# A change to a kernel

A Trainium2 kernel in Tile for eight cores. Each change is traced through the code before it is run; then its result is given, and at the end why.

## The inputs

From the reference program:

~~~python
kernel_name = 'mk_seq_preln_d1_jaxref_r4_1d669d'
~~~

The reference program's inputs, by name, type and shape, before any split over the cores:

~~~text
L0_attn_x: bfloat16 [8, 1024, 256]
L0_attn_ln_g: bfloat16 [256]
L0_attn_ln_b: bfloat16 [256]
L0_attn_W_in: bfloat16 [256, 1024]
L0_attn_conv_w: bfloat16 [512, 1, 4]
L0_attn_conv_b: bfloat16 [512]
L0_attn_W_xproj: bfloat16 [512, 96]
L0_attn_W_dt: bfloat16 [64, 512]
L0_attn_b_dt: bfloat16 [512]
L0_attn_A_log: bfloat16 [512, 16]
L0_attn_D_param: bfloat16 [512]
L0_attn_W_out: bfloat16 [512, 256]
L0_ffn_Wg: bfloat16 [256, 8]
L0_ffn_bg: bfloat16 [8]
L0_ffn_W1: bfloat16 [8, 256, 512]
L0_ffn_b1: bfloat16 [8, 512]
L0_ffn_W2: bfloat16 [8, 512, 256]
L0_ffn_b2: bfloat16 [8, 256]
L0_ffn_gamma: bfloat16 [256]
L0_ffn_beta: bfloat16 [256]
~~~

## The kernel

This version passes the check below.

~~~python
import contextlib
from concourse import mybir
from concourse.masks import make_identity
F = mybir.ActivationFunctionType
A = mybir.AluOpType
BF = mybir.dt.bfloat16
F32 = mybir.dt.float32
ET = mybir.EngineType
TCS = [256, 256, 256, 128, 128]
NCH = len(TCS)
OFF = [sum(TCS[:i]) for i in range(NCH)]
NTS = [t // 128 for t in TCS]
SPU = [512 // t for t in TCS]
UPK = [16 // k for k in SPU]
NUS = [4 * k for k in UPK]
QUICK = [False, False, False, True, True]
GU = [sum(NUS[:i]) for i in range(NCH + 1)]
NST = 16
SEQ = 1024
EPS = 1e-5
def input_shard_spec():
    return {"L0_attn_x": (("core_a", "core_b", "hbm"), None, None)}
def kernel(tc, ins, outs):
    nc = tc.nc
    V, S, P, T = nc.vector, nc.scalar, nc.gpsimd, nc.tensor
    out = outs[0]
    p = {k.replace("L0_", ""): v for k, v in ins.items()}
    x = p["attn_x"]
    events = []
    def at(t, f, *a):
        events.append((t, len(events), f, a))
    with contextlib.ExitStack() as es:
        cst = es.enter_context(tc.sbuf_pool(name="cst", bufs=1))
        sb = es.enter_context(tc.sbuf_pool(name="sb", bufs=2))
        ps = es.enter_context(tc.psum_pool(name="ps", bufs=1))
        def mm():
            return ps.tile([128, 512], F32, name="mm", tag="m", bufs=6)
        xt = cst.tile([128, 8, 256], BF, name="xt")
        xv = x[0, :, :].rearrange("(b q) d -> q b d", q=128)
        Win = cst.tile([128, 2, 1024], BF, name="Win")
        winv = p["attn_W_in"][:, :].rearrange("(k q) n -> q k n", q=128)
        rows = cst.tile([16, 128], BF, name="rows")
        cwr = sb.tile([1, 2048], BF, name="cwr", tag="dg", bufs=4)
        nk = cst.tile([128, 512], BF, name="nk")
        V.memset(nk[:], -1.0 / 256)
        nc.sync.dma_start(out=xt[:, 0:2, :], in_=xv[:, 0:2, :])
        nc.scalar.dma_start(out=Win[:, :, 0:512], in_=winv[:, :, 0:512])
        nc.sync.dma_start(out=cwr[:], in_=p["attn_conv_w"][:, :, :].rearrange("a b c -> b (a c)"))
        r0 = 0
        rowidx = {}
        for nm, ap, eng in (("g", p["attn_ln_g"], nc.sync), ("b", p["attn_ln_b"], nc.sync), ("cb", p["attn_conv_b"], nc.scalar), ("bdt", p["attn_b_dt"], nc.sync), ("D", p["attn_D_param"], nc.sync)):
            k = ap.shape[0] // 128
            eng.dma_start(out=rows[r0:r0 + k, :], in_=ap[:].rearrange("(k q) -> k q", q=128))
            rowidx[nm] = r0
            r0 += k
        nc.scalar.dma_start(out=Win[:, :, 512:], in_=winv[:, :, 512:])
        Alog = cst.tile([128, 4, NST], BF, name="Alog")
        nc.gpsimd.dma_start(out=Alog[:], in_=p["attn_A_log"][:, :].rearrange("(k q) n -> q k n", q=128))
        Wxp = cst.tile([128, 4, 96], BF, name="Wxp")
        nc.sync.dma_start(out=Wxp[:], in_=p["attn_W_xproj"][:, :].rearrange("(k q) n -> q k n", q=128))
        Wdt = cst.tile([64, 512], BF, name="Wdt")
        nc.sync.dma_start(out=Wdt[:], in_=p["attn_W_dt"][:, :])
        nc.sync.dma_start(out=xt[:, 2:8, :], in_=xv[:, 2:8, :])
        I = cst.tile([128, 128], BF, name="I")
        I2 = cst.tile([128, 128, 2], BF, name="I2")
        ones = cst.tile([1, 128], BF, name="ones")
        mhalf = cst.tile([128, 16], F32, name="mhalf")
        neg = cst.tile([128, 128], BF, name="neg")
        sel = cst.tile([32, 32], BF, name="sel")
        sel1 = cst.tile([8, 8, 128], BF, name="sel1")
        vec = cst.tile([128, 16], F32, name="vec")
        cws = sb.tile([128, 4, 512], BF, name="cws", tag="Cb", bufs=4)
        dD = cst.tile([128, 4, 128], BF, name="dD")
        Wc = [cst.tile([128, 2, 512], BF, name=f"Wc{k}") for k in range(4)]
        u = cst.tile([128, 4, SEQ], BF, name="u")
        z = cst.tile([128, 4, SEQ], BF, name="z")
        dl = cst.tile([128, 4, SEQ], BF, name="dl")
        hT = cst.tile([128, 2, 4 + SEQ], BF, name="hT")
        xr = cst.tile([128, 8, 256], BF, name="xr")
        h = cst.tile([128, 8, 256], BF, name="h")
        Bt = cst.tile([128, 8, 16], BF, name="Bt")
        Aneg = cst.tile([128, 4, NST], F32, name="Aneg")
        bs = cst.tile([128, 8, 6], F32, name="bs")
        mv = cst.tile([128, 8, 2], F32, name="mv")
        q = cst.tile([128, 2, 8], F32, name="q")
        qk = cst.tile([128, 4, 8], F32, name="qk")
        cdram = nc.dram_tensor("cdram", [NST, SEQ], BF)
        st = [dict() for _ in range(NCH)]
        W = {}
        def col(nm, i):
            return vec[:, rowidx[nm] + i:rowidx[nm] + i + 1]
        def consts0():
            V.memset(mhalf[:], -0.5)
            P.memset(neg[:], -1.0)
            V.memset(ones[:], 1.0)
            V.memset(hT[:, :, 0:4], 0.0)
            make_identity(nc, I[:])
        at(-5.0, consts0)
        def warm(n):
            pt = ps.tile([128, 512], F32, name="acc", tag="acc", bufs=1)
            for i in range(n):
                T.matmul(pt[:], lhsT=nk[:, 0:128], rhs=nk[:], start=True, stop=True)
        def vecs():
            pr = mm()
            T.matmul(pr[:, 0:16], lhsT=rows[:, :], rhs=I[:16, :16], start=True, stop=True)
            V.tensor_copy(vec[:], pr[:, 0:16])
        def cwp(k):
            pt = mm()
            T.matmul(pt[:], lhsT=ones[:], rhs=cwr[:].rearrange("o (c k) -> o k c", k=4)[:, k, :], start=True, stop=True)
            S.activation(cws[:, k, :], pt[:], F.Copy)
        def wcmul(i):
            k, kt = i // 2, i % 2
            (P if i in (3, 5) else V).tensor_tensor(Wc[k][:, kt, :], Win[:, kt, 0:512], cws[:, k, :], A.mult)
        def late_loads(after0):
            def ld(name, shape, src):
                after = W.get("after", after0)
                t = cst.tile(shape, BF, name=name)
                i = nc.sync.dma_start(out=t[:], in_=src)
                tc.add_manual_dep(i.ins, after.ins.name, mybir.DependencyInfo(mybir.DependencyClass.Sync, mybir.DependencyReason.DATA), reason="late load")
                W[name] = t
            ld("b1", [32, 128], p["ffn_b1"][:, :].rearrange("e (a f) -> (e a) f", f=128))
            ld("Wout", [128, 4, 256], p["attn_W_out"][:, :].rearrange("(k q) n -> q k n", q=128))
            ld("Wg", [128, 2, 8], p["ffn_Wg"][:, :].rearrange("(k q) n -> q k n", q=128))
            ld("b2", [8, 256], p["ffn_b2"][:, :])
            ld("gam", [128, 256], p["ffn_gamma"][:].rearrange("(a d) -> a d", a=1).broadcast_to([128, 256]))
            ld("bet", [128, 256], p["ffn_beta"][:].rearrange("(a d) -> a d", a=1).broadcast_to([128, 256]))
            ld("bg", [1, 8], p["ffn_bg"][:].rearrange("(a d) -> a d", a=1))
            ld("W1", [128, 8, 2, 512], p["ffn_W1"][:, :, :].rearrange("e (k q) f -> q e k f", q=128))
            W["ld"] = ld
        def lateconst():
            V.tensor_copy(I2[:], I[:].rearrange("q (t o) -> q t o", o=1).broadcast_to([128, 128, 2]))
            P.tensor_scalar(sel[:], I[0:32, 0:32], 1.0 / 256, None, A.mult)
            P.tensor_copy(sel1[:], I[0:8, 0:8].rearrange("q (e o) -> q e o", o=1).broadcast_to([8, 8, 128]))
        def lateconst2():
            for k in range(4):
                P.tensor_scalar(dD[:, k, :], I[:], col("D", k), None, A.mult)
        def w1fold(lo, hi):
            if lo == 0:
                cell["fold"] = mm()
                T.matmul(cell["fold"][:, 0:32], lhsT=W["b1"][:, :], rhs=sel[:], start=True, stop=False, skip_group_check=True)
            for j in range(4 * lo, 4 * hi):
                for kt in range(2):
                    T.matmul(cell["fold"][:, j:j + 1], lhsT=W["W1"][:, j // 4, kt, j % 4 * 128:(j % 4 + 1) * 128], rhs=nk[:, 0:1], start=False, stop=j == 31 and kt == 1, skip_group_check=True)
        def w1fold2():
            v = cst.tile([128, 32], BF, name="fv")
            S.activation(v[:], cell["fold"][:, 0:32], F.Copy)
            cell["fv"] = v
        def w1fold2b():
            pt = mm()
            T.matmul(pt[:32, 0:128], lhsT=cell["fv"][:], rhs=I[:], start=True, stop=True)
            cell["fold2"] = pt
        def w1fold3():
            vt = cst.tile([32, 128], BF, name="fvt")
            S.activation(vt[:], cell["fold2"][:32, 0:128], F.Copy)
            cell["vd"] = nc.dram_tensor("vdram", [32, 128], BF)
            nc.sync.dma_start(out=cell["vd"][:, :], in_=vt[:])
        def w1fold4(e):
            nc.gpsimd.dma_start(out=W["W1"][:, e, :, :], in_=cell["vd"][4 * e:4 * e + 4, :].rearrange("(p o a) f -> p o (a f)", p=1, o=1).broadcast_to([128, 2, 512]), accum_op=A.add)
        def pstat(lo, hi):
            for b in range(lo, hi):
                V.bn_stats(bs[:, b, :], xt[:, b, :])
            for b in range(lo, hi):
                V.bn_aggr(mv[:, b, :], bs[:, b, :])
            V.tensor_scalar(q[:, 0, lo:hi], mv[:, lo:hi, 1], 1.0 + EPS, EPS * EPS, A.mult, A.add)
        def ppow(lo, hi):
            P.tensor_tensor(q[:, 0, lo:hi], q[:, 0, lo:hi], mhalf[:, :hi - lo], A.pow)
        def pq1(lo, hi):
            V.tensor_scalar(q[:, 1, lo:hi], mv[:, lo:hi, 1], EPS, None, A.add)
        def pq1p(lo, hi):
            P.tensor_tensor(q[:, 1, lo:hi], q[:, 1, lo:hi], mhalf[:, :hi - lo], A.pow)
        def pq1b(lo, hi):
            V.tensor_scalar(qk[:, 1, lo:hi], q[:, 1, lo:hi], 1.0, None, A.add)
            V.scalar_tensor_tensor(qk[:, 2, lo:hi], mv[:, lo:hi, 0], -1.0, q[:, 1, lo:hi], A.mult, A.mult)
        def ph(lo, hi):
            V.scalar_tensor_tensor(qk[:, 0, lo:hi], mv[:, lo:hi, 0], -1.0, q[:, 0, lo:hi], A.mult, A.mult)
            for b in range(lo, hi):
                i = V.tensor_scalar(h[:, b, :], xt[:, b, :], q[:, 0, b:b + 1], qk[:, 0, b:b + 1], A.mult, A.add)
            return i
        def pxr(lo, hi):
            for b in range(lo, hi):
                P.tensor_scalar(xr[:, b, :], xt[:, b, :], qk[:, 1, b:b + 1], qk[:, 2, b:b + 1], A.mult, A.add)
        def phT(c, cell):
            pt = mm()
            for k in range(2):
                for b in range(2):
                    T.matmul(pt[:, k * 256 + b * 128:k * 256 + (b + 1) * 128], lhsT=h[:, 2 * c + b, k * 128:(k + 1) * 128], rhs=I[:], start=True, stop=True)
            cell["hT", c] = pt
        def phT2(c, cell):
            for k in range(2):
                if c == 0 and k == 1:
                    S.activation(hT[:, k, 4:260], cell["hT", c][:, 256:512], F.Identity, scale=col("g", k), bias=col("b", k))
                    continue
                V.tensor_scalar(hT[:, k, 4 + c * 256:260 + c * 256], cell["hT", c][:, k * 256:(k + 1) * 256], col("g", k), col("b", k), A.mult, A.add)
        def pu(c, kp, cell):
            pt = mm()
            t0 = c * 256
            for kk in range(2):
                k = 2 * kp + kk
                i = 0
                for tap in range(4):
                    for kt in range(2):
                        T.matmul(pt[:, kk * 256:(kk + 1) * 256], lhsT=Wc[tap][:, kt, k * 128:(k + 1) * 128], rhs=hT[:, kt, 1 + tap + t0:257 + tap + t0], start=i == 0, stop=i == 7)
                        i += 1
            cell["u", c, kp] = pt
        def pu2(c, kp, cell, func):
            for kk in range(2):
                k = 2 * kp + kk
                S.activation(u[:, k, c * 256:(c + 1) * 256], cell["u", c, kp][:, kk * 256:(kk + 1) * 256], func, bias=col("cb", k))
        def pz(c, kp, cell):
            pt = mm()
            for kk in range(2):
                k = 2 * kp + kk
                for kt in range(2):
                    T.matmul(pt[:, kk * 256:(kk + 1) * 256], lhsT=Win[:, kt, 512 + k * 128:512 + (k + 1) * 128], rhs=hT[:, kt, 4 + c * 256:260 + c * 256], start=kt == 0, stop=kt == 1)
            cell["z", c, kp] = pt
        def pz2(c, kp, cell, func):
            S.activation(z[:, 2 * kp:2 * kp + 2, c * 256:(c + 1) * 256], cell["z", c, kp][:].rearrange("q (k t) -> q k t", k=2), func)
        def pdbc(c, cell):
            ts = slice(c * 256, (c + 1) * 256)
            pt = mm()
            for k in range(4):
                T.matmul(pt[:96, :256], lhsT=Wxp[:, k, :], rhs=u[:, k, ts], start=k == 0, stop=k == 3)
            pb = pt[:, 256:288]
            for b in range(2):
                for k in range(4):
                    T.matmul(pb[:, b * 16:(b + 1) * 16], lhsT=u[:, k, c * 256 + b * 128:c * 256 + (b + 1) * 128], rhs=Wxp[:, k, 64:80], start=k == 0, stop=k == 3)
            cell["dbc", c], cell["pB", c] = pt, pb
        def pdbc2(c, cell):
            ts = slice(c * 256, (c + 1) * 256)
            dbc = sb.tile([96, 256], BF, name="dbc")
            V.tensor_copy(dbc[:], cell["dbc", c][:96, :256])
            V.tensor_copy(Bt[:, 2 * c:2 * c + 2, :], cell["pB", c][:, :32].rearrange("q (b n) -> q b n", n=16))
            cell["dbcs", c] = dbc
            nc.sync.dma_start(out=cdram[:, ts], in_=dbc[80:96, :])
        def pdt(c, kp, cell):
            pt = mm()
            for kk in range(2):
                k = 2 * kp + kk
                T.matmul(pt[:, kk * 256:(kk + 1) * 256], lhsT=Wdt[:, k * 128:(k + 1) * 128], rhs=cell["dbcs", c][0:64, :], start=True, stop=True)
            cell["dt", c, kp] = pt
        def pdt2(c, kp, cell, func):
            for kk in range(2):
                k = 2 * kp + kk
                S.activation(dl[:, k, c * 256:(c + 1) * 256], cell["dt", c, kp][:, kk * 256:(kk + 1) * 256], func, bias=col("bdt", k))
        def aneg():
            S.activation(Aneg[:], Alog[:], F.Exp)
        def aneg2():
            V.tensor_scalar(Aneg[:], Aneg[:], -1.0, None, A.mult)
        def q0(c):
            d = st[c]
            o, n = OFF[c], TCS[c]
            d["du"] = sb.tile([128, 4, 256], BF, name="du", bufs=1)
            d["duT"] = sb.tile([128, 2, 512], BF, name="duT")
            V.tensor_tensor(d["du"][:, :, :n], dl[:, :, o:o + n], u[:, :, o:o + n], A.mult)
        def qT(c, b):
            d = st[c]
            pt = mm()
            for k in range(4):
                T.matmul(pt[:, k * 128:(k + 1) * 128], lhsT=d["du"][:, k, b * 128:(b + 1) * 128], rhs=I[:], start=True, stop=True)
            d["pT", b] = pt
        def qT2(c, b):
            if c == 0 and b == 0:
                V.tensor_copy(st[c]["duT"][:, b, :], st[c]["pT", b][:])
            else:
                S.activation(st[c]["duT"][:, b, :], st[c]["pT", b][:], F.Copy)
        def qg(c, b, lo=0, hi=8):
            if lo == 0:
                st[c].setdefault("dg", {})[b] = sb.tile([128, 8, 128, 2], BF, name="dg", tag="dg", bufs=4)
            V.tensor_tensor(
                st[c]["dg"][b][:, lo:hi], I2[:].rearrange("q t (o l) -> q o t l", o=1).broadcast_to([128, hi - lo, 128, 2]),
                Bt[:, OFF[c] // 128 + b, 2 * lo:2 * hi].rearrange("q (h o l) -> q h o l", o=1, l=2).broadcast_to([128, hi - lo, 128, 2]), A.mult)
        def qa0(c):
            a0 = sb.tile([128, 4, NST], F32, name="a0")
            V.tensor_tensor(a0[:], Aneg[:], dl[:, :, OFF[c]:OFF[c] + 1].broadcast_to([128, 4, NST]), A.mult)
            st[c]["a0"] = a0
        def qa1(c):
            S.activation(st[c]["a0"][:], st[c]["a0"][:], F.Exp)
        def qC(c):
            n = TCS[c]
            w = 2048 // n
            st[c]["Cb"] = []
            for j in range(16 // w):
                t = sb.tile([128, 2048], BF, name="Cb", tag="Cb", bufs=4)
                W["after"] = nc.sync.dma_start(out=t[:].rearrange("q (n t) -> q n t", t=n), in_=cdram[w * j:w * j + w, OFF[c]:OFF[c] + n].rearrange("(a n) t -> a n t", a=1).broadcast_to([128, w, n]))
                st[c]["Cb"].append(t)
            if c == 0:
                W["ld"]("W2", [128, 8, 4, 256], p["ffn_W2"][:, :, :].rearrange("e (k q) f -> q e k f", q=128))
        NR = 12
        def un(c, i):
            return i // UPK[c], SPU[c] * (i % UPK[c])
        def sbegin(c):
            d = st[c]
            d["carry"] = sb.tile([128, 4, NST], BF, name="carry")
            d["yz"] = sb.tile([128, 4, 256], BF, name="yz")
            if c == 0:
                pairs = [cst.tile([128, 1024], BF, name=f"rg{i}") for i in range(NR // 2)]
                W["ring"] = [pairs[i // 2][:, i % 2 * 512:i % 2 * 512 + 512] for i in range(NR)]
                for t in pairs:
                    V.memset(t[:].rearrange("q (n t) -> q n t", n=4)[:, :, 0:1], 0.0)
                fl = [xt[:].rearrange("q b d -> q (b d)")[:, i * 1024:(i + 1) * 1024] for i in range(2)]
                fl += [w[:].rearrange("q k c -> q (k c)") for w in Wc] + [Win[:, i, :] for i in range(2)] + [hT[:, i, 0:1024] for i in range(2)]
                W["a34"] = fl + [t[:] for t in pairs]
        def sexp(c, i):
            k, n0 = un(c, i)
            n = TCS[c]
            if c == 3:
                a = W["a34"][i]
                for j in range(4):
                    S.activation(a.rearrange("q (h s t) -> q h s t", h=2, t=128)[:, :, j, 1:], dl[:, k, OFF[c]:OFF[c] + 256].rearrange("q (h t) -> q h t", t=128)[:, :, 1:], F.Exp, scale=Aneg[:, k, n0 + j:n0 + j + 1])
                return
            a = W["ring"][(GU[c] + i) % NR].rearrange("q (n t) -> q n t", t=n)
            for j in range(SPU[c]):
                S.activation(a[:, j, 1:], dl[:, k, OFF[c] + 1:OFF[c] + n], F.Exp, scale=Aneg[:, k, n0 + j:n0 + j + 1])
        def azero(i):
            V.memset(W["a34"][i].rearrange("q (s t) -> q s t", t=128)[:, :, 0:1], 0.0)
        def scorr(c, k):
            st[c]["corr", k] = sb.tile([128, NST], BF, name="corr")
            P.tensor_tensor(st[c]["corr", k][:], st[c]["a0"][:, k, :], st[c - 1]["carry"][:, k, :], A.mult)
        def sm(c, i):
            d = st[c]
            k, n0 = un(c, i)
            m = ps.tile([128, 512], F32, name="m", tag="m", bufs=6)
            for _ in range(PAD.get((c, i), 0)):
                T.matmul(m[:], lhsT=nk[:, 0:128], rhs=nk[:], start=True, stop=True)
            ops = []
            for j in range(SPU[c]):
                for b in range(NTS[c]):
                    n = n0 + j
                    ops.append((j * TCS[c] + b * 128, 128, d["duT"][:, b, k * 128:(k + 1) * 128], d["dg"][b][:, n // 2, :, n % 2]))
                if c > 0:
                    ops.append((j * TCS[c], 1, I[:], d["corr", k][:, n0 + j:n0 + j + 1]))
            for jj, (o, wd, lt, rh) in enumerate(ops):
                T.matmul(m[:, o:o + wd], lhsT=lt, rhs=rh, start=jj == 0, stop=jj == len(ops) - 1, skip_group_check=True)
            d["m", i] = m
        def sscan(c, i):
            d = st[c]
            if i % 4 == 0:
                d["s", i // 4] = sb.tile([128, 4, 512], BF, name="s", bufs=3)
            if c < 3:
                V.tensor_tensor_scan(d["s", i // 4][:, i % 4, :], W["ring"][(GU[c] + i) % NR], d["m", i][:], 0.0, A.mult, A.add)
            else:
                V.tensor_tensor_scan(d["s", i // 4][:, i % 4, :], W["a34"][i][:, (c - 3) * 512:(c - 2) * 512], d["m", i][:], 0.0, A.mult, A.add)
        def sr(c, i):
            d = st[c]
            k, n0 = un(c, i)
            n = TCS[c]
            r = sb.tile([128, 512], BF, name="r", bufs=6)
            eng = V if (c == NCH - 1 and i in (11, 13, 15)) else P
            o = n0 * n % 2048
            eng.tensor_tensor(r[:], d["s", i // 4][:, i % 4, :], d["Cb"][n0 * n // 2048][:, o:o + 512], A.mult)
            d["r", i] = r
            if i % 4 == 3 and c + 1 < NCH:
                lo = SPU[c] * (i // 4 * 4 % UPK[c])
                P.tensor_copy(d["carry"][:, k, lo:lo + 4 * SPU[c]], d["s", i // 4][:].rearrange("q a (n t) -> q (a n) t", t=n)[:, :, n - 1])
        def sy(c, i):
            d = st[c]
            k, n0 = un(c, i)
            n, g = TCS[c], SPU[c]
            if i % 16 == 0:
                d["y"] = ps.tile([128, 512], F32, name="y", tag="y", bufs=1)
                for e in range(g):
                    T.matmul(d["y"][:, e * n:(e + 1) * n], lhsT=dD[:, k + e, :], rhs=u[:, k + e, OFF[c]:OFF[c] + n], start=e == 0, stop=False, skip_group_check=True)
            for j in range(g):
                T.matmul(d["y"][:, (k % g) * n:(k % g + 1) * n], lhsT=I[:], rhs=d["r", i][:, j * n:(j + 1) * n], start=False, stop=i % 16 == 15 and j == g - 1, skip_group_check=True)
        def syz(c, kp):
            d = st[c]
            n, g = TCS[c], SPU[c]
            V.tensor_tensor(d["yz"][:, g * kp:g * kp + g, :n], d["y"][:].rearrange("q (k t) -> q k t", k=g), z[:, g * kp:g * kp + g, OFF[c]:OFF[c] + n], A.mult)
        def ln_stats(c, src):
            d = st[c]
            NT, n = NTS[c], TCS[c]
            b_ = sb.tile([128, 2, 6], F32, name="bst2")
            m_ = sb.tile([128, 2, 2], F32, name="mv2")
            d["lq"] = sb.tile([128, 2, 2], F32, name="lq")
            d["lm"] = m_
            for b in range(NT):
                V.bn_stats(b_[:, b, :], src(b))
            for b in range(NT):
                V.bn_aggr(m_[:, b, :], b_[:, b, :])
            V.tensor_scalar(d["lq"][:, 0, :NT], m_[:, :NT, 1], EPS, None, A.add)
        def ln_pow(c):
            d = st[c]
            NT, n = NTS[c], TCS[c]
            P.tensor_tensor(d["lq"][:, 0, :NT], d["lq"][:, 0, :NT], mhalf[:, :NT], A.pow)
        def ln_nb(c):
            d = st[c]
            NT, n = NTS[c], TCS[c]
            V.scalar_tensor_tensor(d["lq"][:, 1, :NT], d["lm"][:, :NT, 0], -1.0, d["lq"][:, 0, :NT], A.mult, A.mult)
        def m1(c):
            d = st[c]
            NT, n = NTS[c], TCS[c]
            pt = mm()
            for b in range(NT):
                o = pt[:, b * 256:(b + 1) * 256]
                for k in range(4):
                    T.matmul(o, lhsT=d["yz"][:, k, b * 128:(b + 1) * 128], rhs=W["Wout"][:, k, :], start=k == 0, stop=False)
                T.matmul(o, lhsT=I[:], rhs=xr[:, OFF[c] // 128 + b, :], start=False, stop=True)
            d["p1"] = pt
        def m1b(c):
            d = st[c]
            NT, n = NTS[c], TCS[c]
            d["x2"] = sb.tile([128, 2, 256], F32, name="x2", bufs=1)
            S.activation(d["x2"][:].rearrange("q b d -> q (b d)")[:, :NT * 256], d["p1"][:, :NT * 256], F.Copy)
        def m2(c):
            d = st[c]
            NT, n = NTS[c], TCS[c]
            d["xf"] = sb.tile([128, 2, 256], BF, name="xf")
            d["x2b"] = sb.tile([128, 2, 256], BF, name="x2b")
            for b in range(NT):
                if c < NCH - 1:
                    S.activation(d["xf"][:, b, :], d["x2"][:, b, :], F.Identity, scale=d["lq"][:, 0, b:b + 1], bias=d["lq"][:, 1, b:b + 1])
                else:
                    V.tensor_scalar(d["xf"][:, b, :], d["x2"][:, b, :], d["lq"][:, 0, b:b + 1], d["lq"][:, 1, b:b + 1], A.mult, A.add)
        def m2b(c):
            d = st[c]
            NT, n = NTS[c], TCS[c]
            P.tensor_tensor(d["x2b"][:, :NT], d["x2"][:, :NT], W["bet"][:].rearrange("q (o d) -> q o d", o=1).broadcast_to([128, NT, 256]), A.add)
        def m3(c):
            d = st[c]
            NT, n = NTS[c], TCS[c]
            pt = mm()
            for k in range(2):
                for b in range(NT):
                    T.matmul(pt[:, k * n + b * 128:k * n + (b + 1) * 128], lhsT=d["xf"][:, b, k * 128:(k + 1) * 128], rhs=I[:], start=True, stop=True)
            d["p3"] = pt
        def m3b(c):
            d = st[c]
            NT, n = NTS[c], TCS[c]
            d["xfp"] = sb.tile([128, 2, 256], BF, name="xfp")[:, :, :n]
            S.activation(d["xfp"], d["p3"][:, :2 * n].rearrange("q (k t) -> q k t", k=2), F.Copy, bias=1.0)
        def m4(c):
            d = st[c]
            NT, n = NTS[c], TCS[c]
            pt = mm()
            for b in range(NT):
                for k in range(2):
                    T.matmul(pt[:, b * 8:b * 8 + 8], lhsT=d["xfp"][:, k, b * 128:(b + 1) * 128], rhs=W["Wg"][:, k, :], start=k == 0, stop=False)
                    T.matmul(pt[:, b * 8:b * 8 + 8], lhsT=neg[:], rhs=W["Wg"][:, k, :], start=False, stop=False)
                T.matmul(pt[:, b * 8:b * 8 + 8], lhsT=ones[:], rhs=W["bg"][:], start=False, stop=True)
            d["p4"] = pt
        def m4b(c):
            d = st[c]
            NT, n = NTS[c], TCS[c]
            nt = NT
            lg = sb.tile([128, 2, 8], F32, name="lg")[:, :nt]
            top = sb.tile([128, 2, 8], F32, name="top")[:, :nt]
            d["lg"], d["top"] = lg, top
            d["ex"] = sb.tile([128, 2, 8], F32, name="ex")[:, :nt]
            V.tensor_copy(lg, d["p4"][:, :nt * 8].rearrange("q (b e) -> q b e", e=8))
            for b in range(nt):
                V.max(top[:, b, :], lg[:, b, :])
            V.tensor_tensor(d["ex"], lg, top[:, :, 0:1].broadcast_to([128, nt, 8]), A.subtract)
        def m4e(c):
            d = st[c]
            S.activation(d["ex"], d["ex"], F.Exp)
        def m4c(c):
            d = st[c]
            NT, n = NTS[c], TCS[c]
            nt = NT
            w = sb.tile([128, 2, 8], F32, name="w")[:, :nt]
            sm_ = sb.tile([128, 2, 1], F32, name="sm")[:, :nt]
            d["wb"] = sb.tile([128, 2, 8], BF, name="wb")[:, :nt]
            V.tensor_tensor(w, d["lg"], d["top"][:, :, 1:2].broadcast_to([128, nt, 8]), A.is_ge)
            V.tensor_tensor(w, w, d["ex"], A.mult)
            V.reduce_sum(sm_, w, axis=mybir.AxisListType.X)
            V.reciprocal(sm_, sm_[:])
            V.tensor_tensor(d["wb"], w, sm_.broadcast_to([128, nt, 8]), A.mult)
        def m5(c):
            d = st[c]
            NT, n = NTS[c], TCS[c]
            pw = mm()
            for b in range(NT):
                T.matmul(pw[:8, b * 128:(b + 1) * 128], lhsT=d["wb"][:, b, :], rhs=I[:], start=True, stop=True)
            d["pw"] = pw
        def m5b(c):
            d = st[c]
            NT, n = NTS[c], TCS[c]
            d["wT"] = sb.tile([8, 256], BF, name="wT")[:, :n]
            V.tensor_copy(d["wT"], d["pw"][:8, :n])
        def m5c(c):
            d = st[c]
            n = TCS[c]
            dr = nc.dram_tensor(f"wdram{c}", [8, n], BF)
            nc.sync.dma_start(out=dr[:, :], in_=d["wT"])
            d["wB"] = sb.tile([128, 8, 256], BF, name="wB", bufs=1)[:, :, :n]
            nc.sync.dma_start(out=d["wB"], in_=dr[:, :].rearrange("(o e) t -> o e t", o=1).broadcast_to([128, 8, n]))
        def m6(c):
            d = st[c]
            NT, n = NTS[c], TCS[c]
            tag = "acc" if c < NCH - 1 else "y"
            d["acc"] = ps.tile([128, 512], F32, name=tag, tag=tag, bufs=1)
            for b in range(NT):
                o = d["acc"][:, b * 256:(b + 1) * 256]
                T.matmul(o, lhsT=d["wT"][:, b * 128:(b + 1) * 128], rhs=W["b2"][:], start=b == 0, stop=False, skip_group_check=True)
                T.matmul(o, lhsT=I[:], rhs=d["xf"][:, b, :], start=False, stop=False, skip_group_check=True)
        def wsel(c, e):
            n, g = TCS[c], SPU[c]
            pt = mm()
            for j in range(g):
                T.matmul(pt[:, j * n:(j + 1) * n], lhsT=sel1[:, e + j, :], rhs=st[c]["wT"], start=True, stop=True)
                st[c]["ws", e + j] = pt[:, j * n:(j + 1) * n]
            st[c]["wp", e] = pt
        def wselb(c, e):
            n, g = TCS[c], SPU[c]
            if e == 0:
                st[c]["wB"] = sb.tile([128, 8, 256], BF, name="wB", bufs=1)[:, :, :n]
            S.activation(st[c]["wB"][:, e:e + g, :], st[c]["wp", e][:].rearrange("q (j t) -> q j t", t=n), F.Copy)
        def mxe(c, e):
            d = st[c]
            n = TCS[c]
            xe = sb.tile([128, 2, 256], BF, name="xe", bufs=3)
            src = d["ws", e] if c == NCH - 1 else d["wB"][:, e, :]
            V.tensor_tensor(xe[:, :, :n], d["xfp"], src.rearrange("q (a t) -> q a t", a=1).broadcast_to([128, 2, n]), A.mult)
            d["xe", e] = xe
        def mw1(c, e, fp):
            d = st[c]
            n, g = TCS[c], SPU[c]
            pt = mm() if c < NCH - 1 or e % 2 else ps.tile([128, 512], F32, name="m", tag="m", bufs=6)
            for ff in range(g):
                fi = g * fp + ff
                for kt in range(2):
                    T.matmul(pt[:, ff * n:(ff + 1) * n], lhsT=W["W1"][:, e, kt, fi * 128:(fi + 1) * 128], rhs=d["xe", e][:, kt, :n], start=kt == 0, stop=kt == 1)
            d["ph", e, fp] = pt
        def mrelu(c, e, fp):
            d = st[c]
            hh = sb.tile([128, 512], BF, name="hh", bufs=4)
            if (c == NCH - 1 and e % 2):
                V.tensor_scalar(hh[:], d["ph", e, fp][:], 0.0, None, A.max)
            else:
                S.activation(hh[:], d["ph", e, fp][:], F.Relu)
            d["hh", e, fp] = hh
        def mw2(c, e, fp):
            d = st[c]
            n, g = TCS[c], SPU[c]
            last = e == 7 and fp == 4 // g - 1
            for b in range(NTS[c]):
                for ff in range(g):
                    T.matmul(d["acc"][:, b * 256:(b + 1) * 256], lhsT=d["hh", e, fp][:, ff * n + b * 128:ff * n + (b + 1) * 128], rhs=W["W2"][:, e, g * fp + ff, :], start=False, stop=last and b == NTS[c] - 1 and ff == g - 1, skip_group_check=True)
        def m9(c):
            d = st[c]
            NT, n = NTS[c], TCS[c]
            o = sb.tile([128, 2, 256], BF, name="o")
            d["o"] = o
            for b in range(NT):
                if c < NCH - 1:
                    S.activation(o[:, b, :], d["acc"][:, b * 256:(b + 1) * 256], F.Identity, scale=d["lq"][:, 0, b:b + 1], bias=d["lq"][:, 1, b:b + 1])
                else:
                    V.tensor_scalar(o[:, b, :], d["acc"][:, b * 256:(b + 1) * 256], d["lq"][:, 0, b:b + 1], d["lq"][:, 1, b:b + 1], A.mult, A.add)
        def m10(c):
            d = st[c]
            NT, n = NTS[c], TCS[c]
            o = d["o"]
            E = P if c < NCH - 1 else V
            E.tensor_tensor(o[:, :NT], o[:, :NT], W["gam"][:].rearrange("q (o d) -> q o d", o=1).broadcast_to([128, NT, 256]), A.mult)
            E.tensor_tensor(o[:, :NT], o[:, :NT], d["x2b"][:, :NT], A.add)
        def gather(c):
            d = st[c]
            NT, n = NTS[c], TCS[c]
            if c == NCH - 1:
                ev = h[:]
            else:
                ev = sb.tile([128, 4096], BF, name="ev", bufs=1)[:, :8 * NT * 256].rearrange("q (r f) -> q r f", r=8)
            with tc.collective(replica_groups=[list(range(8))], shared_outs=[ev], sems=1) as cc:
                (recv,) = cc.sems
                cc.remote_dma_broadcast_einops(ev, d["o"][:].rearrange("q b d -> q (b d)")[:, :NT * 256], remote_sem=recv, repeat="R p f -> S p R f")
                cc.wait_inc(recv, 16, acquire=[ev])
            for b in range(NT):
                for hf in range(2 if c == NCH - 1 else 1):
                    w = 8 if c < NCH - 1 else 4
                    (nc.scalar if hf else nc.sync).dma_start(
                        out=out[hf * w:hf * w + w, OFF[c] + b * 128:OFF[c] + (b + 1) * 128, :].rearrange("r q d -> q r d"), in_=ev[:, hf * w:hf * w + w, b * 256:(b + 1) * 256])
        cell = {}
        PAD = {}
        at(-4.9, warm, 6)
        for k in range(4):
            at(-4.8 + .01 * k, cwp, k)
        at(-4.6, pstat, 0, 2)
        def phf():
            late_loads(ph(0, 2))
        at(-4.55, ppow, 0, 2)
        at(-4.5, phf)
        at(-4.45, phT, 0, cell)
        for i, tw in enumerate((-4.44, -4.43, -4.42, -4.41, -4.2, -4.2, -4.19, -4.18)):
            at(tw, wcmul, i)
        at(-4.4, vecs)
        at(-4.3, phT2, 0, cell)
        at(-4.25, warm, 4)
        at(-4.0, aneg)
        at(-3.99, lateconst)
        at(-3.98, aneg2)
        at(-3.9, pstat, 2, 8)
        at(-3.89, ppow, 2, 8)
        at(-3.88, pq1, 0, 8)
        at(-3.87, pq1p, 0, 8)
        at(-3.86, lateconst2)
        at(-3.75, ph, 2, 8)
        at(-3.74, pq1b, 0, 8)
        for kp in range(2):
            at(-3.8 + .2 * kp, pu, 0, kp, cell)
            at(-3.7 + .2 * kp, pu2, 0, kp, cell, F.Silu)
        at(-3.2, pdbc, 0, cell)
        at(-3.15, pdbc2, 0, cell)
        at(-3.12, warm, 6)
        for kp in range(2):
            at(-3.1 + .1 * kp, pdt, 0, kp, cell)
            at(-3.05 + .1 * kp, pdt2, 0, kp, cell, F.Softplus)
        at(-2.9, warm, 8)
        at(-2.9, qC, 0)
        at(-2.8, qg, 0, 0, 0, 8)
        at(-2.8, qg, 0, 1, 0, 3)
        at(-2.7, q0, 0)
        for b in range(2):
            at(-2.2 + .02 * b, qT, 0, b)
            at(-2.15 + .02 * b, qT2, 0, b)
        at(-2.14, sexp, 0, 0)
        at(-2.3, sbegin, 0)
        tasks = {}
        X = {'corr': -38.417, 'exp': 17.143, 'e3s': 0.541, 'e3': -46.922, 'sm': 9.209, 'sr': 34.715, 'sy': 1.321, 'syz': -30.399, 'P1': 2.439, 'P2': 32.703, 'P3': 49.193, 'Q': 21.234, 'fold': 19.969, 'fold4': 156.646, 'fold4s': 10.381, 'M': [4.32, -3.81, 2.22, 10.18, -27.11], 'span': [7.73, 7.81, 4.66, 7.4, 2.85], 'te': [11.54, 31.78, 10.39, 29.45, 74.02], 'xe': 35.631, 'mw2': 1.932, 't2': 54.216, 'w': 0.002, 'xr': 66.627, 'xrs': 74.493}
        def key(f, a):
            return (f.__name__,) + tuple(v for v in a if isinstance(v, int))
        def task(pr, eng, dur, f, *a, deps=(), acq=(), rel=(), lat=0.0, fset=None, lock=None, k=None):
            k = k or key(f, a)
            assert k not in tasks, k
            tasks[k] = dict(pr=pr, eng=eng, dur=dur, f=f, a=a, deps=[d for d in deps if d], acq=acq, rel=rel, lat=lat, fset=fset, lock=lock)
        free = dict(m=6, mlead=4, s=3, r=6, y=1, acc=1, hh=4, xe=3, wB=1, x2=1, du=0, duT=1, dg=1, corr=2, Cb=1, a0=2)
        U = 1.5
        TT = [U * GU[c] for c in range(NCH + 1)]
        GRP = [0, 1, 2, 3, 3]
        def unit(g):
            c = max(j for j in range(NCH) if GU[j] <= g)
            return c, g - GU[c]
        for c in range(NCH):
            T0, g, n = TT[c], GRP[c], NUS[c]
            for k in range(4):
                if c > 0:
                    last = UPK[c] * (k + 1) - 1
                    pk = [("sr", c - 1, i) for i in range(UPK[c - 1] * k, UPK[c - 1] * (k + 1)) if i % 4 == 3]
                    task(T0 + U * (UPK[c] * k - X["corr"]), "Pool", .15, scorr, c, k, deps=[("qa1", c)] + pk, acq=["corr"], rel=["a0"] if k == 3 else ())
            for i in range(n):
                t = T0 + U * i
                k = i // UPK[c]
                if c < 3 and c + i:
                    gu = GU[c] + i - NR
                    task(t - X["exp"], "ACT", .8, sexp, c, i, fset="exp", deps=[("pdt2", g, k // 2) if g else None, ("sscan",) + unit(gu) if gu >= 0 else None])
                elif c == 3:
                    dp = [("pxr", 7, 8)] if i < 2 else [("pz", 3, 1), ("pu", 3, 1)] if i < 10 else [("sscan", 2, 21 + 2 * (i - 10)), ("sscan", 2, 20 + 2 * (i - 10))]
                    task(T0 + X["e3s"] * i - X["e3"], "ACT", 1.6, sexp, c, i, fset="exp", deps=dp + [("pdt2", 3, 0), ("pdt2", 3, 1)])
                    task(t - 6, "DVE", .08, azero, i, deps=dp)
                task(t - X["sm"], "PE", .36, sm, c, i, acq=["m", "mlead"], rel=["corr"] if c and i % UPK[c] == UPK[c] - 1 else (), deps=([("qT2", c, b) for b in range(NTS[c])] if c else []) + [("qg", c, b) + ((3, 8) if c == 0 and b else ()) for b in range(NTS[c]) if c or (b == 1 and i % 8 > 2)] + [("scorr", c, k) if c else None])
                if i == n - 1:
                    tasks["sm", c, i]["rel"] = list(tasks["sm", c, i]["rel"]) + ["duT"] + ["dg"]
                task(t, "DVE", 1.12, sscan, c, i, deps=[("sexp", min(c, 3), i), ("sm", c, i), ("azero", i) if c >= 3 else None], acq=["s"] if i % 4 == 0 else (), rel=["m", "mlead"])
                onv = (c == NCH - 1 and i in (11, 13, 15))
                task(t + X["sr"], "DVE" if onv else "Pool", .35 if onv else 1.11 + (.3 if i % 4 == 3 else 0), sr, c, i, deps=[("sscan", c, i), ("qC", c)] + [("sr", c, j) for j in (i - 1, i - 2, i - 3) if i % 4 == 3], acq=["r"], rel=(["s"] if i % 4 == 3 else []) + (["Cb"] if i == n - 1 else []))
                task(t + X["sy"], "PE", .3 + (.35 if i % 16 == 0 else 0), sy, c, i, deps=[("sr", c, i), ("sy", c, i - 1) if i else None], acq=["y"] if i % 16 == 0 else (), rel=["r"])
                if i % 16 == 15:
                    task(t + X["syz"], "DVE", .6, syz, c, i // 16, deps=[("sy", c, i), ("pz2", g, 0), ("pz2", g, 1)], rel=["y"])
        def timeP(c, t):
            task(t, "PE", .35, phT, c, cell, acq=["m"])
            task(t + 1.2, "DVE", .92, phT2, c, cell, deps=[("phT", c)], rel=["m"])
            for kp in range(2):
                task(t + 2.6 + 2.4 * kp, "PE", 2.3, pu, c, kp, cell, deps=[("phT2", c), ("phT2", c - 1) if c > 1 else None], acq=["m"])
                task(t + 6.0 + .01 * kp, "ACT", .72, pu2, c, kp, cell, F.Silu, deps=[("pu", c, 0), ("pu", c, 1), ("pz", c, 0)], rel=["m"], fset="silu", lock=("silu", c))
                task(t + 5.0 + 1.4 * kp, "PE", .57, pz, c, kp, cell, deps=[("phT2", c)], acq=["m"])
                task(t + 6.2 + .2 * kp, "ACT", .5, pz2, c, kp, cell, F.Silu, deps=[("pz", c, kp)], rel=["m"], fset="silu", lock=("silu", c))
            task(t + 7.3, "PE", .75, pdbc, c, cell, deps=[("pu2", c, 0), ("pu2", c, 1)], acq=["m"])
            task(t + 7.5, "DVE", .45, pdbc2, c, cell, deps=[("pdbc", c)], rel=["m"])
            for kp in range(2):
                task(t + 7.7 + .5 * kp, "PE", .32, pdt, c, kp, cell, deps=[("pdbc2", c)], acq=["m"])
                task(t + 8.5 + .01 * kp, "ACT", .72, pdt2, c, kp, cell, F.Softplus, deps=[("pdt", c, 0), ("pdt", c, 1)], rel=["m"], fset="softplus", lock=("sp", c))
        def timeQ(c):
            g, T0 = GRP[c], TT[c] - X["Q"]
            task(T0 - 40, "SP", 0, qC, c, deps=[("pdbc2", g)], acq=["Cb"], lat=7.0)
            task(T0 - 12, "DVE", .6 if NTS[c] == 2 else .34, q0, c, deps=[("pdt2", g, 0), ("pdt2", g, 1)], acq=["du", "duT"])
            for b in range(NTS[c]):
                task(T0 - 11.5, "PE", .3, qT, c, b, deps=[("q0", c)], acq=["m"], rel=["du"] if b == NTS[c] - 1 else ())
                task(T0 - 11, "ACT", .48, qT2, c, b, deps=[("qT", c, b)], rel=["m"])
                task(T0 - 11 + 3 * b, "DVE", 1.14, qg, c, b, deps=[("pdbc2", g)], acq=["dg"] if b == 0 else ())
            task(T0 - 10.0, "DVE", .14, qa0, c, deps=[("pdt2", g, 0), ("pdt2", g, 1)], acq=["a0"])
            task(T0 - 9.5, "ACT", .2, qa1, c, deps=[("qa0", c)], fset="exp")
        task(0.0, "DVE", .8, qg, 0, 1, 3, 8)
        for kp in range(2):
            task(9.0, "PE", .57, pz, 0, kp, cell, acq=["m"])
            task(9.5, "ACT", .5, pz2, 0, kp, cell, F.Silu, deps=[("pz", 0, kp)], rel=["m"], fset="silu", lock=("silu", 1))
        timeP(1, X["P1"])
        timeP(2, X["P2"])
        timeP(3, X["P3"])
        for c in range(1, NCH):
            timeQ(c)
        for b in range(8):
            task(X["xr"] + X["xrs"] * b, "Pool", .6, pxr, b, b + 1)
        for j in range(8):
            task(X["fold"] + j, "PE", .5, w1fold, j, j + 1, acq=["m"] if j == 0 else (), deps=[("w1fold", j - 1, j) if j else ("at", 20)])
        task(34, "ACT", .13, w1fold2, deps=[("w1fold", 7, 8)], rel=["m"])
        task(34, "PE", .1, w1fold2b, deps=[("w1fold2",)], acq=["m"])
        task(34, "ACT", .2, w1fold3, deps=[("w1fold2b",)], rel=["m"], lat=2.5)
        for e in range(8):
            task(X["fold4"] + X["fold4s"] * e, "Pool", 1.0, w1fold4, e, deps=[("w1fold3",)], lat=4.0)
        def timeM(c):
            last = c == NCH - 1
            t = TT[c + 1] + X["M"][c]
            NT = NTS[c]
            two = NT == 2
            task(t, "PE", .7 * NT, m1, c, deps=[("syz", c, j) for j in range(NUS[c] // 16)] + [("pxr", OFF[c] // 128 + b, OFF[c] // 128 + b + 1) for b in range(NT)], acq=["m"])
            task(t, "ACT", .27 * NT, m1b, c, deps=[("m1", c), ("ln_stats", c) if last else None], rel=["m"], acq=["x2"])
            src = "p1" if last else "x2"
            def lnx():
                ln_stats(c, lambda b: st[c]["p1"][:, b * 256:(b + 1) * 256] if last else st[c]["x2"][:, b, :])
            task(t, "DVE", .45 * NT + .15, lnx, deps=[("m1", c) if last else ("m1b", c)], k=("ln_stats", c))
            task(t, "Pool", .68, ln_pow, c, deps=[("ln_stats", c)])
            task(t, "DVE", .1, ln_nb, c, deps=[("ln_pow", c)])
            task(t, "DVE" if last else "ACT", .4 * NT, m2, c, deps=[("ln_nb", c), ("m1b", c)])
            task(t, "Pool", .6 * NT, m2b, c, deps=[("m2", c)], rel=["x2"])
            task(t, "PE", .16 * NT, m3, c, deps=[("m2", c)], acq=["m"])
            task(t, "ACT", .25 * NT, m3b, c, deps=[("m3", c)], rel=["m"])
            task(t, "PE", .15 * NT, m4, c, deps=[("m3b", c)], acq=["m"])
            task(t, "DVE", .6, m4b, c, deps=[("m4", c)], rel=["m"])
            task(t, "ACT", .11, m4e, c, deps=[("m4b", c)], fset="exp")
            task(t, "DVE", .8, m4c, c, deps=[("m4e", c)])
            task(t, "PE", .1 * NT, m5, c, deps=[("m4c", c)], acq=["m"])
            task(t, "DVE", .2 + .08 * NT, m5b, c, deps=[("m5", c)], rel=["m"])
            task(t + .2, "PE", .3 * NT, m6, c, deps=[("m5b", c)], acq=["y" if last else "acc"])
            if not QUICK[c]:
                task(t + .2, "SP", 0, m5c, c, deps=[("m5b", c)], acq=["wB"], lat=7.5)
            g = SPU[c]
            span = X["span"][c]
            for e in range(8):
                s_ = t + X["te"][c] + span * e
                if e % g == 0 and QUICK[c]:
                    task(t + .1 * e, "PE", .3, wsel, c, e, deps=[("m5b", c)], acq=["m"] + (["wB"] if e == 0 and not last else []))
                    if not last:
                        task(t + .1 * e, "ACT", .48, wselb, c, e, deps=[("wsel", c, e), ("wselb", c, e - g) if e else None], rel=["m"])
                task(s_ - X["xe"], "DVE", .34, mxe, c, e, deps=[("wsel" if last else "wselb", c, e // g * g) if QUICK[c] else ("m5c", c), ("m3b", c), ("mxe", c, e - 1) if e else None], acq=["xe"], rel=(["m"] if last and e % g == g - 1 else []) + (["wB"] if e == 7 and not last else []))
                nf = 4 // g
                for fp in range(nf):
                    pv = ("mw1", c, e, fp - 1) if fp else ("mw1", c, e - 1, nf - 1) if e else None
                    task(s_, "PE", .6, mw1, c, e, fp, deps=[("mxe", c, e), ("w1fold4", e), pv], acq=["m"], rel=["xe"] if fp == nf - 1 else ())
                    v = last and e % 2
                    task(s_, "DVE" if v else "ACT", .6 if v else .48, mrelu, c, e, fp, deps=[("mw1", c, e, fp)], acq=["hh"], rel=["m"])
                    pv = ("mw2", c, e, fp - 1) if fp else ("mw2", c, e - 1, nf - 1) if e else None
                    task(s_ + X["mw2"], "PE", .57, mw2, c, e, fp, deps=[("mrelu", c, e, fp), ("m6", c), pv], rel=["hh"])
            def lna():
                ln_stats(c, lambda b: st[c]["acc"][:, b * 256:(b + 1) * 256])
            def lnap():
                ln_pow(c)
            def lnan():
                ln_nb(c)
            t2 = t + X["t2"]
            task(t2, "DVE", .45 * NT + .15, lna, deps=[("mw2", c, 7, 4 // g - 1), ("m2", c)], k=("lna", c))
            task(t2, "Pool", .68, lnap, deps=[("lna", c)], k=("lnap", c))
            task(t2, "DVE", .1, lnan, deps=[("lnap", c)], k=("lnan", c))
            task(t2, "DVE" if last else "ACT", .45 * NT, m9, c, deps=[("lnan", c)], rel=["y" if last else "acc"])
            task(t2, "DVE" if last else "Pool", .4 * NT if last else 1.15 * NT, m10, c, deps=[("m9", c), ("m2b", c)])
            task(t2 + (0 if last else 6), "Pool", .1, gather, c, deps=[("m10", c), ("gather", c - 1) if c else None], lat=4.0)
        for c in range(NCH):
            timeM(c)
        done = {("at", 20): 20.0, ("qC", 0): 6.5, ("sexp", 0, 0): 2.4}
        avail = dict(ACT=2.8, DVE=2.4, PE=2.9, Pool=0.0, SP=0.0)
        fset, lock = "exp", None
        locks = {}
        for k, v in tasks.items():
            if v["lock"]:
                locks.setdefault(v["lock"], set()).add(k)
            for d in v["deps"]:
                assert d in tasks or d in done, (k, d)
        pools = {r: [0.0] * n for r, n in free.items()}
        pools["du"] = [0.0]
        order = []
        succ = {}
        need = {}
        cand = {}
        for k, v in tasks.items():
            ds = [d for d in v["deps"] if d not in done]
            need[k] = len(set(ds))
            for d in set(ds):
                succ.setdefault(d, []).append(k)
            if not ds:
                cand[k] = max([0.0] + [done[d] for d in v["deps"]])
        while cand:
            best = None
            for k, ready in cand.items():
                v = tasks[k]
                if v["eng"] == "ACT" and lock and v["lock"] != lock and (v["fset"] or v["lock"]):
                    continue
                ready = max(ready, avail[v["eng"]])
                ok = True
                for r in v["acq"]:
                    if not pools[r]:
                        ok = False
                        break
                    ready = max(ready, min(pools[r]))
                if not ok:
                    continue
                c_ = ready + X["w"] * v["pr"]
                if best is None or c_ < best[0]:
                    best = (c_, k, ready)
            assert best, sorted(cand)[:30]
            k, ready0 = best[1], best[2]
            v = tasks[k]
            dur = v["dur"]
            if v["eng"] == "ACT" and v["fset"] and v["fset"] != fset:
                dur += 1.28
                fset = v["fset"]
            for r in v["acq"]:
                pools[r].remove(min(pools[r]))
            end = ready0 + dur
            avail[v["eng"]] = end
            done[k] = end + .22 + v["lat"]
            for r in v["rel"]:
                pools[r].append(end + .2)
            if v["lock"]:
                lock = v["lock"]
                locks[lock].discard(k)
                if not locks[lock]:
                    lock = None
            del cand[k]
            for d in succ.get(k, ()):
                need[d] -= 1
                if not need[d]:
                    cand[d] = max(done[x] for x in tasks[d]["deps"])
            order.append((ready0, len(order), v["f"], v["a"], k))
        assert len(order) == len(tasks)
        pe = sorted((s, done[k] - .22 - tasks[k]["lat"], k) for s, _, _, _, k in order if tasks[k]["eng"] == "PE")
        prev = 0.0
        for j, (s, e, k) in enumerate(pe):
            if k[0] == "sm":
                busy = min(sum(max(0.0, min(b, x + 3.4) - max(a, x)) for a, b, _ in pe) for x in (s - 3.4, s - 1.7, s))
                gap = s - prev
                if busy < 2.4 and gap > .25:
                    PAD[k[1:]] = min(5, int(gap / .23))
            prev = e
        events.sort(key=lambda e: e[:2])
        order.sort(key=lambda e: e[:2])
        with tc.manual_schedule(engines={ET.Activation, ET.DVE, ET.PE, ET.Pool}):
            for _, _, f, a in events:
                f(*a)
            for _, _, f, a, k in order:
                if k[0] == "qa0" or k[:3] == ("sexp", 0, 0):
                    pass
                if k[0] == "qa0":
                    sbegin(k[1])
                f(*a)
~~~

## The check

Each version is built for the chip and then run in the instruction-level simulator with its race detector on. The run must end, and the outputs must be finite and agree with the reference within bounds. A version can fail by a data race, a semaphore race, a deadlock, NaN or inf, wrong values, a read of memory that it has not written, or a refusal by the build. The simulator fills memory that was never written with NaN and refuses most reads of bytes that still belong to an earlier tile. Tile gives a tile its slot at its first write; tiles of one tag take their slots in the order in which the code first writes them, while other ready work may be reordered; a deadlock over slots is found when the kernel is built.

## Change 1, to the kernel above

~~~diff
--- before.py
+++ after.py
@@ -615,7 +615,7 @@
         at(-2.14, sexp, 0, 0)
         at(-2.3, sbegin, 0)
         tasks = {}
-        X = {'corr': -38.417, 'exp': 17.143, 'e3s': 0.541, 'e3': -46.922, 'sm': 9.209, 'sr': 34.715, 'sy': 1.321, 'syz': -30.399, 'P1': 2.439, 'P2': 32.703, 'P3': 49.193, 'Q': 21.234, 'fold': 19.969, 'fold4': 156.646, 'fold4s': 10.381, 'M': [4.32, -3.81, 2.22, 10.18, -27.11], 'span': [7.73, 7.81, 4.66, 7.4, 2.85], 'te': [11.54, 31.78, 10.39, 29.45, 74.02], 'xe': 35.631, 'mw2': 1.932, 't2': 54.216, 'w': 0.002, 'xr': 66.627, 'xrs': 74.493}
+        X = {'corr': -13.018, 'exp': 17.164, 'e3s': 1.17, 'e3': -62.393, 'sm': 11.883, 'sr': 34.861, 'sy': 1.518, 'syz': -7.352, 'P1': 2.016, 'P2': 31.614, 'P3': 49.694, 'Q': 16.004, 'fold': 25.376, 'fold4': 128.952, 'fold4s': 2.985, 'M': [5.05, -5.39, 2.22, 10.18, -34.15], 'span': [7.73, 4.46, 4.66, 5.54, 3.71], 'te': [11.54, 64.32, 10.39, 28.14, 65.51], 'xe': 51.831, 'mw2': 1.957, 't2': 38.097, 'w': 0.002, 'xr': 30.041, 'xrs': 77.704}
         def key(f, a):
             return (f.__name__,) + tuple(v for v in a if isinstance(v, int))
         def task(pr, eng, dur, f, *a, deps=(), acq=(), rel=(), lat=0.0, fset=None, lock=None, k=None):
~~~

### Trace

1. There is one hunk, one line: the dictionary `X`. It touches no buffer, bank, tag, shape or index directly. It alters only the `pr` arguments of `task(...)`: scorr, sexp, sm, sr, sy, syz, P1 to P3, Q, fold, `fold4`, `fold4s`, pxr, and timeM offsets `M`, `span`, `te`, `xe`, `mw2`, `t2`. `'w'` stays 0.002 and `M` keeps five entries.

2. How a priority reaches the machine. `c_ = ready + X["w"] * v["pr"]` picks the next task, and `order.sort(key=lambda e: e[:2])` emits by start time. A shift of 100 in `pr` moves a choice by 0.2 us, so the list stays nearly greedy. Can emission precede a dependency? `done[k] = end + .22 + v["lat"]`, and a candidate becomes ready no sooner than that. A consumer always sorts after its producer. Every edge named in `deps` survives any `X`.

3. Modelled slots. `m=6`, `s=3`, `r=6`, `hh=4`, `xe=3`, `y`, `acc`, `wB`, `x2` equal the real `bufs`; `duT`, `dg`, `Cb` are stricter than or equal to their real counts in chunks. Releases come at `end + .2`, after the last reader is emitted. These tags cannot form a cycle through reordering.

4. The order of `pxr`, whose dependency is partial. `sexp(3, 0)` overwrites `xt` and, of the `pxr` tasks, waits only on `("pxr", 7, 8)`. Could `pxr(3, 4)` come later? All eight have no deps and share Pool; priorities are 30.041, 107.7, 185.4, up to 573.97, with a positive step. Lower is taken first, so 7 is last. The overwrite is covered.

5. Wc, Win and hT as `a34[2..9]`: deps `("pz", 3, 1), ("pu", 3, 1)`. The new P values 2.016, 31.614, 49.694 still increase, so phT(1), phT(2), phT(3) enter PE in that order. pz(0) at 9.0 has no dep but m and is far below P3. kp=0 precedes kp=1 by 1.4 or 2.4. Earlier reads stay earlier.

6. Ring pairs as `a34[10..15]`: GU = 0, 32, 64, 96, 112. For i=10, sscan(2,20) has 84 % 12 = 0 and sscan(2,21) has slot 1; i=15 gives 30 and 31, slots 10 and 11. Those are the last uses, by explicit deps.

7. `sscan` with i % 4 != 0 reads `d["s", i // 4]` with no dep on the unit that created it. Can unit 1 go first? sm priorities rise by 1.5 per unit and its deps agree within a group, apart from the early qg gate; sexp priorities rise by 1.5, or 1.17 for chunk 3. Through the `pxr` dependency, an inversion needs sexp(3,2) done while sexp(3,0) waits for pxr 7 until scan 3 starts. At Pool time 0 most pxr tasks fill the idle start: seven at 0.6 us end near 4.2, before sr(0,0) is ready near 4.8. The eighth needs a later Pool gap of about a microsecond, with over a hundred microseconds available. Inversion looks unlikely.

8. Tags absent from `free` include yz, xf, x2b, xfp, wT, lq, two slots each. Does the change invite it? m2b(4) has pr 192 - 34.15 = 157.85, and m10(2) has 146.22 + 38.10 = 184.3. However, m2b(4) follows syz(4), the end of all scans, over 140 us of DVE time; chunk 2's FFN becomes ready about 32 units earlier and needs about 19 us of PE. FFN 1 now has te 64.32, starting at 154.9 rather than 124, ending near 186; that is the squeeze. In ready time it is still greedy, and mxe(1,·) at 103 to 134 competes well with scans of chunk 2 at 96 to 142. The margin shrinks but appears to remain.

9. lq: lna tiles are serialised by `acc`, ln_stats by `x2`, except the last chunk. Three tiles between stats and `ln_nb` would need a coincidence of about a microsecond.

10. Locks: sexp must feed sscan while pu and pz take m. P1 is slightly earlier, and `sexp` for the first ring slots still outranks pz2(0), so pu(1) is placed before the silu lock holds ACT. `assert best` should hold.

11. Weighing: values and races are guarded by deps plus Tile's own waits. The riskiest access is the first write of x2b or xfp for chunk 4 against chunk 2's readers, closed by `deps=[("syz", c, j) ...]` on m1, which puts it late. A slot deadlock is the only serious alternative; a pass is forecast.

Verdict before the run: it passes the check (chance of passing: 72 in 100).

### Result

The version passed the check.

## Why change 1 passed

A near version deadlocked:

~~~text
concourse.bass_interp.DeadlockException: Deadlock detected!
Tile x2b_3814 (needed by I-3824, InstTensorTensor from kernel.py::417) is waiting for a slot of tag 'x2b' (without tag= or offset=, a tile's tag is its name) of pool 'sb' (bufs=2); all of that tag's slots are held by x2b_2964, x2b_3425.
If the tiles on a line above must be live at the same time, raise bufs= for their tag or give some of them another tag.
Core 0, ins I-3845, InstTensorTensor from kernel.py::384 deadlocked waiting for instruction I-3824, InstTensorTensor from kernel.py::417 to start in instruction I-3845
[cut]
~~~

From that version to this one:

~~~diff
--- before.py
+++ after.py
@@ -616,5 +616,5 @@
         at(-2.3, sbegin, 0)
         tasks = {}
-        X = {'corr': 39.656, 'exp': 18.165, 'e3s': 9.134, 'e3': -94.87, 'sm': 9.863, 'sr': 21.846, 'sy': 0.432, 'syz': 0.541, 'P1': 2.134, 'P2': 35.847, 'P3': 47.444, 'Q': 17.395, 'fold': 39.716, 'fold4': 29.47, 'fold4s': 18.922, 'M': [-1.39, -10.7, -0.65, 0.97, -50.22], 'span': [7.82, 7.18, 4.7, 9.98, 6.23], 'te': [17.82, 47.42, 15.03, 58.79, 128.26], 'xe': 51.601, 'mw2': 4.104, 't2': -1.319, 'w': 0.002, 'xr': -79.046, 'xrs': -87.047}
+        X = {'corr': -13.018, 'exp': 17.164, 'e3s': 1.17, 'e3': -62.393, 'sm': 11.883, 'sr': 34.861, 'sy': 1.518, 'syz': -7.352, 'P1': 2.016, 'P2': 31.614, 'P3': 49.694, 'Q': 16.004, 'fold': 25.376, 'fold4': 128.952, 'fold4s': 2.985, 'M': [5.05, -5.39, 2.22, 10.18, -34.15], 'span': [7.73, 4.46, 4.66, 5.54, 3.71], 'te': [11.54, 64.32, 10.39, 28.14, 65.51], 'xe': 51.831, 'mw2': 1.957, 't2': 38.097, 'w': 0.002, 'xr': 30.041, 'xrs': 77.704}
         def key(f, a):
             return (f.__name__,) + tuple(v for v in a if isinstance(v, int))
~~~

Change 1 only alters priorities, so, `assert best` apart, it can break only what no dependency or modelled slot protects. One such place is the tag `x2b`. It has two slots, is first written by `m2b` on Pool and is last read by `m10`, also on Pool for `c < NCH - 1`. If `m2b(c+2)` is emitted before `m10(c)`, Pool waits in order for a slot that only its own later instruction can free.

`x2b` is missing from `free`, and neither `m1` nor `m2b` depends on an earlier `m10`. Only the emitted order keeps this right, and that order follows from `X`.

The near version shows the break. A third `x2b` tile waits for a slot while two are held. Counted so that `X` is line 618, as the diff has it, `kernel.py::417` is the `P.tensor_tensor` of `m2b` and `kernel.py::384` that of `ln_pow`. So I-3845 is a Pool operation queued behind I-3824.

The message does not name the chunks. `fold4` is one entry that shifts the order: on a backlogged Pool, `w1fold4(7)` has priority 161.92 there, after `sr` units up to about 93. Here it has 149.85, after units up to about 76, so FFN 0 and `m10(0)` could finish sooner. A late `fold4` alone does not make the fault, though: the starting kernel has 229.31, after every `sr` unit, and passes. The changed `M`, `te` and `span` shift the same contest. No run isolates one entry.

The rule comes from the message (two slots, both held) and the code. The pass shows only that these numbers avoid it when the kernel is built.

On a chip. No chip run of this version is shown, and a pass in the simulator leaves that open.

The trace in hindsight. The forecast was right. Step 8 decided it: it named the tag absent from `free`, and Pool blocking on itself. It left the margin at "appears to remain", a guess, and tested only chunks 2 and 4, not 0 and 2 or 1 and 3.

Step 11 is false where it says the access is "closed by `deps=[("syz", c, j) ...]` on m1". That edge delays the writer but does not order it after `m10(c-2)`. The near version carries the same edge and deadlocked on this tag.

Steps 7, 9 and 10 also rested on estimates ("looks unlikely", "should hold"). The pass settles them for this build only. The priorities in steps 4 and 8 recount correctly.

To carry over. When a change only retunes the priorities of a list scheduler, list the tags missing from its slot model, and for each with two slots and one tile per chunk check on every chunk pair that the last reader of chunk c is emitted before the first write of chunk c+2. A dependency that merely delays the writer does not order it behind that reader.
